# A change to a kernel

A Trainium2 kernel in raw Bass. Each change is traced through the code before it is run; then its result is given, and at the end why.

## The inputs

The reference program's inputs, by name, type and shape:

~~~text
L0_attn_a_x: float32 [4, 1024, 256]
L0_attn_a_norm_w: float32 [256]
L0_attn_a_in_proj_w: float32 [1024, 256]
L0_attn_a_conv_w: float32 [512, 1, 4]
L0_attn_a_conv_b: float32 [512]
L0_attn_a_x_proj_w: float32 [48, 512]
L0_attn_a_dt_proj_w: float32 [512, 16]
L0_attn_a_dt_proj_b: float32 [512]
L0_attn_a_A_log: float32 [512, 16]
L0_attn_a_D_param: float32 [512]
L0_attn_a_out_proj_w: float32 [256, 512]
L0_attn_b_wq: float32 [256, 256]
L0_attn_b_wk: float32 [256, 256]
L0_attn_b_wv: float32 [256, 256]
L0_attn_b_wo: float32 [256, 256]
L0_attn_b_Aq: float32 [256, 8]
L0_attn_b_Bq: float32 [8, 256]
L0_attn_b_Av: float32 [256, 8]
L0_attn_b_Bv: float32 [8, 256]
L0_ffn_fast_b: float32 [16, 16]
L0_ffn_w_fc: float32 [1024, 256]
L0_ffn_w_proj: float32 [256, 1024]
L0_ffn_u: float32 [1024, 16]
L0_ffn_v: float32 [16, 256]
L0_ffn_gate: float32 []
L1_attn_a_W_qkv: float32 [768, 256]
L1_attn_a_b_qkv: float32 [768]
L1_attn_b_ln1_w: float32 [256]
L1_attn_b_ln1_b: float32 [256]
L1_attn_b_q_w: float32 [256, 256]
L1_attn_b_q_b: float32 [256]
L1_attn_b_k_w: float32 [256, 256]
L1_attn_b_k_b: float32 [256]
L1_attn_b_v_w: float32 [256, 256]
L1_attn_b_v_b: float32 [256]
L1_attn_b_o_w: float32 [256, 256]
L1_attn_b_o_b: float32 [256]
L1_attn_b_ln2_w: float32 [256]
L1_attn_b_ln2_b: float32 [256]
L1_attn_b_fc_w: float32 [1024, 256]
L1_attn_b_fc_b: float32 [1024]
L1_attn_b_proj_w: float32 [256, 1024]
L1_attn_b_proj_b: float32 [256]
L1_ffn_gate_w: float32 [256, 8]
L1_ffn_gate_bias: float32 [8]
L1_ffn_w_gate: float32 [8, 256, 128]
L1_ffn_w_up: float32 [8, 256, 128]
L1_ffn_w_down: float32 [8, 128, 256]
L1_ffn_sw_gate: float32 [256, 256]
L1_ffn_sw_up: float32 [256, 256]
L1_ffn_sw_down: float32 [256, 256]
~~~

## The kernel

This version passes the check below. Parts that the changes do not touch are left out, as marked.

~~~python
from contextlib import ExitStack
import numpy as np
import concourse.bass as bass
from concourse import mybir
from concourse.alu_op_type import AluOpType as ALU
F32 = mybir.dt.float32
BF16 = mybir.dt.bfloat16
ACT = mybir.ActivationFunctionType
AX = mybir.AxisListType
P = 128
B, L, D = 4, 1024, 256
T = B * L
TILES = T // P
GT = 4
# ... lines 15 to 27 left out
    def keep(self, name, shape, dt=F32):
        return self.stack.enter_context(self.nc.sbuf_tensor(name, shape, dt))
    def keep_ffn(self, name, shape, dt=F32):
# ... lines 31 to 47 left out
    def sb(self, name, shape, dt=F32):
        return self.stack.enter_context(self.nc.sbuf_tensor(f"{self.stage}_{name}", shape, dt))
    def ps(self, name, shape, dt=F32):
        return self.stack.enter_context(self.nc.psum_tensor(f"{self.stage}_{name}", shape, dt))
    def sem(self, name):
        self.sems.append(self.nc.alloc_semaphore(f"{self.stage}_{name}"))
        return self.sems[-1]
class Norm:
# ... lines 56 to 75 left out
    def moments(self, dve, g):
# ... lines 77 to 79 left out
        dve.sem_inc(self.stats_seen, 1)
# ... lines 81 to 159 left out
def stage_mamba(c):
    nc = c.nc
    bc = nc.dram_tensor("mamba_bc", (2 * NS, T), F32, kind="Internal").ap()
    with Local(c, "mamba") as s:
        banks = s.ps("banks", [P, 8, 512])
# ... lines 165 to 187 left out
        names = ("loaded consts w_ready taps_ready a_ready z_added carry_ready xi_filled xi_copied conv_filled conv_copied u_ready "
                 "z_filled z_copied sz_ready xp_filled xd_ready bc_stored dt_filled abs_ready exp_ready ln_ready relu_ready "
# ... lines 190 to 194 left out
        def sem(n):
            return S[n]
# ... lines 197 to 204 left out
        with nc.Block() as block:
            @block.sync
            def _(sp):
                sp.sem_inc(sem("bc_stored"), START["bc_stored"])
# ... lines 209 to 214 left out
                sp.wait_ge(sem("consts"), 1)
# ... lines 216 to 232 left out
            def _(pe):
# ... lines 234 to 283 left out
                def sums(g, n):
# ... lines 285 to 288 left out
                    pe.matmul(banks[:, SUMS + k % PAIR, :], c.ident[:, :], hc[:, n % RING, :], start=(st == 0), stop=True,
                              skip_group_check=True).then_inc(sem("hc_used"), 1)
# ... lines 291 to 310 left out
                pe.wait_ge(sem("consts"), 2)
# ... lines 312 to 373 left out
            def _(act):
                def front(g, v, n, first=False):
# ... lines 376 to 412 left out
                    if n == EXP_AT:
                        for k in range(CB):
                            act.wait_ge(sem("abs_ready"), g * CB + k + 1)
                            act.activation(ex[:, k, :], ex[:, k, :], ACT.Exp, scale=-1.0).then_inc(sem("exp_ready"), 1)
                    if n == LN_AT:
                        for k in range(CB):
                            act.wait_ge(sem("exp_ready"), g * CB + k + 1)
# ... lines 420 to 454 left out
            def _(dve):
# ... lines 456 to 505 left out
                for n in ("z_added", "h_ready", "hc_ready", "hc_used", "skip_ready", "yg_ready", "out_used", "out_filled",
                          "delta_ready"):
                    dve.sem_inc(sem(n), START[n])
                dve.memset(wdt[:, :], 0.0).then_inc(sem("consts"), 1)
                dve.memset(xd[:, :], 0.0).then_inc(sem("consts"), 1)
# ... lines 511 to 530 left out
def prepare_ffn(c):
# ... lines 532 to 536 left out
    with Local(c, "ffnprep") as s:
# ... lines 538 to 549 left out
        diag = s.sb("diag", [P, KD, P])
# ... lines 551 to 559 left out
        with nc.Block() as block:
# ... lines 561 to 569 left out
            def _(dve):
                done = 0
                def matrix(first, last, n, scaled):
                    nonlocal done
                    for i in range(first, last):
                        dve.tensor_reduce(scale[:, i:i + 1], rows[i][0], AX.X, ALU.add, apply_absolute_value=True).then_inc(step, 1)
# ... lines 576 to 584 left out
                    for i in range(first, last):
                        w, up, _ = rows[i]
                        size, times = (scale[:, i:i + 1], (ALU.mult,)) if scaled else (None, ())
                        dve.tensor_scalar(up, w, half[:, i:i + 1], size, ALU.is_gt, *times).then_inc(step, 1)
                        dve.wait_ge(step, done + 1)
                        dve.tensor_scalar(w, w, nhalf[:, i:i + 1], size, ALU.is_lt, *times).then_inc(step, 1)
# ... lines 591 to 601 left out
                for k in range(KD):
                    dve.tensor_scalar(diag[:, k, :], c.ident[:, :], scale[:, HB + k:HB + k + 1], None, ALU.mult)\
                       .then_inc(diag_ready, 1)
            @block.tensor
            def _(pe):
# ... lines 607 to 612 left out
                for k in range(KD):
                    for n in range(2):
                        for b in range(4):
                            pe.matmul(pw[:, 2 * k + n, b * P:(b + 1) * P], wfc[:, 4 * n + b, k * P:(k + 1) * P],
                                      c.ident[:, :], start=(b == 0), stop=False, skip_group_check=True)
                        mm = pe.matmul(pw[:, 2 * k + n, :], v[:, k * P:(k + 1) * P], ufT[:, n * 512:(n + 1) * 512],
                                       start=False, stop=True, skip_group_check=True)
# ... lines 620 to 629 left out
                for k in range(KD):
                    mm = pe.matmul(psc[:, k * P:(k + 1) * P], ones[:, :], diag[:, k, :], start=True, stop=True)
# ... lines 632 to 645 left out
def stage_ffn(c, name):
    nc = c.nc
    w1T, w2T, w2s = c.prepared["ffn"]
    with Local(c, name) as s:
# ... lines 650 to 659 left out
        y_ready, ys_ready, y_used = s.sem("y_ready"), s.sem("ys_ready"), s.sem("y_used")
# ... lines 661 to 666 left out
        with nc.Block() as block:
            @block.tensor
            def _(pe):
# ... lines 670 to 678 left out
                def down(g, v):
                    pe.wait_ge(lo_ready, g * HB + HB)
                    for j in range(GT):
# ... lines 682 to 687 left out
                        if j % 2 == 1:
                            mm.then_inc(y_ready, 1)
# ... lines 690 to 715 left out
            def _(act):
                def split(g, v):
                    for b in range(HB + 2):
# ... lines 719 to 723 left out
                        if 1 <= b < HB + 1:
                            act.wait_ge(h_ready, g * HB + b)
                            if b == 1 and not (isinstance(g, int) and g < 2):
                                act.wait_ge(y_ready, g * 2 - 2)
# ... lines 728 to 738 left out
            def _(dve):
                def split(g, v):
                    for b in range(HB + 2):
# ... lines 742 to 753 left out
                        if b >= 2:
                            dve.wait_ge(mid_ready, g * HB + b - 1)
                            if b == 2 and not (isinstance(g, int) and g < 2):
                                dve.wait_ge(y_ready, g * 2 - 2)
                            dve.tensor_tensor(hs[:, v, b - 2, 2, :], rest[:, (b - 2) % HR, :], hs[:, v, b - 2, 1, :],
                                              ALU.subtract).then_inc(lo_ready, 1)
                def add(g):
                    for i in range(2):
                        dve.wait_ge(y_ready, g * 2 + i + 1)
                        if not (isinstance(g, int) and g == 0):
                            dve.wait_ge(y_used, g * 2 + i - 1)
                        dve.tensor_tensor(ys[:, i, :], yp[:, 2 * i:2 * i + 2, :].rearrange("p a n -> p (a n)"),
                                          w2s[:, :, :].rearrange("p a n -> p (a n)"), ALU.mult).then_inc(ys_ready, 1)
                    for i in range(2):
                        dve.wait_ge(ys_ready, g * 2 + i + 1)
                        pair = c.x_pair(g * 2 + i)
                        dve.tensor_tensor(pair, ys[:, i, :], pair, ALU.add).then_inc(y_used, 1)
# ... lines 771 to 794 left out
                add(G - 1)
AH, AD = 16, 16
PARTS = 6
KS = PARTS * AD
KM = KS + 2
Q_TILES = L // P
HG = 4
QUADS = AH // HG
VP = 32
BLOCKS = 2 * QUADS
STEPS = tuple((kt, max(kt * P, half * 512), (half + 1) * 512 - max(kt * P, half * 512))
              for half in range(2) for kt in range((half + 1) * GT))
CHUNKS = tuple((qt, at, min(512, (qt + 1) * P - at)) for qt in range(Q_TILES) for at in range(0, (qt + 1) * P, 512))
PER = len(STEPS)
KSTEPS = QUADS * PER
LEAD = PER
SLOTS = 3
LORA_SCALE = 4.0
LORA_R = 8
def stage_attn(c):
    nc = c.nc
    with Local(c, "attn") as s:
        banks = s.ps("banks", [P, 8, 512])
        norm = Norm(c, s, trp=banks[:, 0:2, :])
        w = s.sb("w", [P, KD, 3 * D])
        wo = s.sb("wo", [P, KD, D])
        rope = s.sb("rope", [P, Q_TILES, 2, AD])
        causal = s.sb("causal", [P, 3, P], BF16)
        ra = s.sb("ra", [P, 2, 2 * AH, AD])
        rb = s.sb("rb", [P, 2, 2 * AH, AD])
        rr = s.sb("r", [P, 2, 2, 2 * AH, AD])
        r, r1 = rr[:, 0], rr[:, 1]
        causal32 = ra[:, 0, 0:3 * P // AD, :].rearrange("p a d -> p (a d)").rearrange("p (i n) -> p i n", n=P)
        loraA, loraB = (rb[0:LORA_R, i].rearrange("p a d -> p (a d)").rearrange("p (i n) -> p i n", n=D) for i in range(2))
        stk = s.sb("stk", [P, 4, 2 * AH, KM], BF16)
        qT = s.sb("qT", [KM, 2, AH, 512], BF16)
        kT = s.sb("kT", [KM, AH, L], BF16)
        v = s.sb("v", [P, Q_TILES, AH, AD])
        vh = s.sb("vh", [P, 2, HG, Q_TILES, VP])
        mp = s.sb("mp", [P, 2, HG, GT, 2])
        nm = s.sb("nm", [P, 2, HG * GT])
        nmb = s.sb("nmb", [P, 2, 2, HG * GT], BF16)
        nmT = s.sb("nmT", [2 * HG * GT, 2, P], BF16)
# ... lines 838 to 849 stand in the diff
        START = {"qp_used": 2, "p3_ready": 2, "r_ready": 2, "r1_ready": 2, "evac_act": 1, "evac_dve": 1, "ring_used": 16,
                 "exp_ready": SLOTS, "pv_done": 2 + 2 * PER, "vh_ready": 1, "ov_ready": 2, "m_loaded": 32, "oT_ready": 1, "y_used": 1}
        bf = [banks[:, i, :].bitcast(BF16).rearrange("p (h n) -> p h n", n=P) for i in range(8)]
        LAST = Q_TILES + 2
        def block_of(step):
            return step // PER * 2 + (step % PER >= GT), step % PER in (0, GT), step % PER in (GT - 1, PER - 1)
        def starts(n):
            return n // 2 * PER + n % 2 * GT
        def max_at(n):
            return starts(n + 1) - LEAD
        def turn_at(n):
            return starts(n + 1) + 2
        AT, items = {}, 0
        for step in range(-LEAD, KSTEPS + 3):
            for j in range(HG):
                if step + LEAD < KSTEPS:
                    AT["chunk", step + LEAD, j] = items
                    items += 1
                for n in range(BLOCKS):
                    if j == 1 and step == max_at(n):
                        AT["max", n] = items
                        items += 1
            for n in range(BLOCKS):
                if step == turn_at(n):
                    AT["turn", n] = items
                    items += 1
        RING = items
        with nc.Block() as block:
            @block.sync
            def _(sp):
                sp.sem_inc(sem("m_loaded"), START["m_loaded"])
                for i, n in enumerate(("attn_wq", "attn_wk", "attn_wv")):
                    sp.dma_start(w[:, :, i * D:(i + 1) * D], c.ins[n].rearrange("(k p) n -> p k n", p=P)).then_inc(sem("loaded"), 16)
                sp.dma_start(wo[:, :, :], c.ins["attn_wo"].rearrange("(k p) n -> p k n", p=P)).then_inc(sem("loaded"), 16)
                for i, n in enumerate("qv"):
                    sp.dma_start(loraA[:, i, :], c.ins[f"attn_A{n}T"]).then_inc(sem("loaded"), 16)
                    sp.dma_start(loraB[:, i, :], c.ins[f"attn_B{n}"]).then_inc(sem("loaded"), 16)
                sp.dma_start(rope[:, :, :, :].rearrange("p t a d -> p t (a d)"), c.ins["rope"]).then_inc(sem("loaded"), 16)
                sp.dma_start(causal32[:, :, :], c.ins["causal"]).then_inc(sem("loaded"), 16)
                with sp.Fori(0, B) as b:
                    for n in range(BLOCKS):
                        sp.wait_ge(sem("ring_used"), b * RING + AT["max", n] + 1 + START["ring_used"])
                        sp.dma_start(qT[KS:KM, n % 2, n // 2 * HG:n // 2 * HG + HG, :].rearrange("a h n -> a (h n)"), nmT[:, n % 2, :])\
                          .then_inc(sem("m_loaded"), 16)
            @block.tensor
            def _(pe):
                def project(b, t):
                    at, j = 2 + 2 * (t % 2), t % GT
                    pe.wait_ge(sem("qp_used"), b * Q_TILES + t + 1)
                    for n, size, bank in ((0, 512, at), (512, 256, at + 1)):
                        for k in range(KD):
                            mm = pe.matmul(banks[:, bank, 0:size], norm.xT[:, k, j * P:(j + 1) * P], w[:, k, n:n + size],
                                           start=(k == 0), stop=(k == KD - 1))
                    mm.then_inc(sem("qkv_filled"), 1)
                def stack_transposes(b, t):
                    T0 = b * Q_TILES + t
                    pe.wait_ge(sem("p3_ready"), T0 + 3)
                    pe.wait_ge(sem("dup_ready"), T0 + 1)
                    for i in range(4):
                        if i == 0:
                            pe.wait_ge(sem("evac_act"), T0 * 3 + 1)
                        if i == 2:
                            pe.wait_ge(sem("evac_act"), T0 * 3 + 2)
                        if i == 3:
                            pe.wait_ge(sem("evac_dve"), T0 + 2)
                        for n in range(8):
                            mm = pe.transpose(bf[6 + i % 2][0:KM, n, :], stk[:, t % 4, i * 8 + n, :], causal[:, 2, :])
                        mm.then_inc(sem("stT_filled"), 1)
                def slot(b, item):
                    pe.wait_ge(sem("ring_used"), b * RING + AT[item] - SLOTS + 1 + START["ring_used"])
                    return AT[item] % SLOTS
                def scores_q(b, m, j):
# ... lines 922 to 934 stand in the diff
                    kt, at, size = STEPS[step % PER]
                    if first and j == 0:
                        pe.wait_ge(sem("m_loaded"), (b * BLOCKS + n) * 16 + 16 + START["m_loaded"])
                    pe.wait_ge(sem("exp_ready"), b * (KSTEPS * HG) + step * HG + j + 1)
                    diag, bank = at == kt * P, SLOTS + (step * HG + j) % SLOTS
                    mm = pe.matmul(banks[:, bank, 0:size], kT[:, h, kt * P:(kt + 1) * P], qT[:, n % 2, h, at - n % 2 * 512:at - n % 2 * 512 + size],
                                   start=True, stop=not diag, skip_group_check=True)
                    if diag:
                        mm = pe.matmul(banks[:, bank, 0:P], causal[:, 2, :], causal[:, 1, :],
                                       start=False, stop=True, skip_group_check=True)
                    mm.then_inc(sem("st_filled"), 1)
                def values(b, step):
                    n, first, last = block_of(step)
                    half, q = n % 2, n // 2
                    kt, at, size = STEPS[step % PER]
                    pe.wait_ge(sem("exp_ready"), b * (KSTEPS * HG) + step * HG + HG + START["exp_ready"])
                    if first:
                        pe.wait_ge(sem("vh_ready"), b * QUADS + q + 1 + START["vh_ready"])
                        pe.wait_ge(sem("ov_ready"), b * BLOCKS + n + 1)
                    for j in range(HG):
                        mm = pe.matmul(banks[j * VP:(j + 1) * VP, 6 + half, at - half * 512:at - half * 512 + size],
                                       vh[:, q % 2, j, kt, :], probs[step % 2][:, j, 0:size], start=first, stop=last,
                                       skip_group_check=True)
                    mm.then_inc(sem("pv_done"), 1)
                def max_transpose(b, n):
                    at_ring = slot(b, ("max", n))
                    pe.wait_ge(sem("m_ready"), b * BLOCKS + n + 1)
                    pe.transpose(bf[at_ring][0:2 * HG * GT, 0, :], nmb[:, n % 2, :, :].rearrange("p a q -> p (a q)"),
                                 causal[:, 2, :]).then_inc(sem("ring_filled"), 1)
                def turn(b, n):
                    at_ring = slot(b, ("turn", n))
                    pe.wait_ge(sem("ov_ready"), b * BLOCKS + n + 1 + START["ov_ready"])
                    for t in range(GT):
                        mm = pe.transpose(banks[:, at_ring, t * P:(t + 1) * P],
                                          ov[:, n % 2 * 512 + t * P:n % 2 * 512 + (t + 1) * P], c.ident[:, :])
                    mm.then_inc(sem("ring_filled"), 1)
                def heads(b):
                    for step in range(-LEAD, KSTEPS + 3):
                        for j in range(HG):
                            if 0 <= step < KSTEPS:
                                scores_k(b, step, j)
                            if step + LEAD < KSTEPS:
                                scores_q(b, step + LEAD, j)
                            for n in range(BLOCKS):
# ... lines 979 to 985 left out
                pe.sem_inc(sem("pv_done"), START["pv_done"])
# ... lines 987 to 993 left out
                pe.wait_ge(sem("consts"), 3)
                with pe.Fori(0, B) as b:
                    pe.wait_ge(sem("ring_used"), b * RING + START["ring_used"])
                    pe.wait_ge(sem("ov_ready"), b * BLOCKS + START["ov_ready"])
                    pe.wait_ge(sem("exp_ready"), b * (KSTEPS * HG) + START["exp_ready"])
                    pe.wait_ge(sem("y_used"), b * 2 + 1)
                    for t in range(-1, LAST):
                        if t + 1 < Q_TILES:
                            if (t + 1) % GT == 0:
                                g = b * 2 + (t + 1) // GT
                                if t + 1 == 0:
                                    pe.wait_ge(sem("oT_ready"), b * (2 * KD) + 1)
# ... lines 1006 to 1016 left out
                    pe.wait_ge(sem("ring_used"), b * RING + RING + START["ring_used"])
                    pe.wait_ge(sem("oT_ready"), b * (2 * KD) + 1)
                    for u in range(2):
# ... lines 1020 to 1023 left out
                        mm.then_inc(sem("oT_filled"), 1)
                    for u in range(2):
                        pe.wait_ge(sem("oT_ready"), (b * 2 + u) * KD + KD + 1)
# ... lines 1027 to 1030 left out
                        mm.then_inc(sem("y_ready"), 1)
            @block.gpsimd
            def _(pool):
                norm.pool_prologue(pool)
                pool.sem_inc(sem("r_ready"), START["r_ready"])
                pool.sem_inc(sem("vh_ready"), START["vh_ready"])
                def sequence(b, last=False):
                    norm.power(pool, b * 2 + 1)
                    for t in range(Q_TILES + 1):
# ... lines 1040 to 1044 left out
                        if t >= 1:
                            m = t - 1
                            st = stk[:, m % 4, :, 0:KS].rearrange("p h (a d) -> p h a d", d=AD)
                            pool.wait_ge(sem("p1_ready"), b * Q_TILES + m + 1)
                            pool.sem_inc(sem("parts_seen"), 1)
# ... lines 1050 to 1053 left out
                    pool.sem_inc(sem("parts_seen"), 1)
                    for q in range(QUADS):
                        pool.wait_ge(sem("pv_done"), b * KSTEPS + (q - 1) * PER + START["pv_done"])
                        pool.sem_inc(sem("parts_seen"), 1)
                        pool.tensor_copy(vh[:, q % 2, :, :, 0:AD],
                                         v[:, :, q * HG:(q + 1) * HG, :].rearrange("p t h d -> p h t d"))\
                            .then_inc(sem("vh_ready"), 1)
# ... lines 1061 to 1067 left out
            def _(act):
                def evac(b, t, i):
                    act.wait_ge(sem("stT_filled"), (b * Q_TILES + t) * 4 + i + 1)
                    rows = KS if i < 2 else KM
                    heads8 = slice(i % 2 * 8, i % 2 * 8 + 8)
                    if i < 2:
                        dst = qT[0:rows, t // GT, heads8, t % GT * P:(t % GT + 1) * P]
                    else:
                        dst = kT[0:rows, heads8, t * P:(t + 1) * P]
# ... lines 1077 to 1086 left out
                def exps(b, step, j):
                    size = STEPS[step % PER][2]
                    act.wait_ge(sem("st_filled"), b * (KSTEPS * HG) + step * HG + j + 1)
                    if j == 0:
                        act.wait_ge(sem("pv_done"), b * KSTEPS + step - 1 + START["pv_done"])
                    act.activation(probs[step % 2][:, j, 0:size], banks[:, SLOTS + (step * HG + j) % SLOTS, 0:size], ACT.Exp, scale=AD ** -0.5)\
                       .then_inc(sem("exp_ready"), 1)
                def copy_sums(b, n):
                    act.wait_ge(sem("pv_done"), b * KSTEPS + starts(n + 1) + START["pv_done"])
                    turned = AT["turn", n - 2] if n >= 2 else AT["turn", n + BLOCKS - 2] - RING
                    act.wait_ge(sem("ring_used"), b * RING + turned + 1 + START["ring_used"])
                    act.copy(ov[:, n % 2 * 512:(n % 2 + 1) * 512], banks[:, 6 + n % 2, :]).then_inc(sem("ov_ready"), 1)
# ... lines 1099 to 1106 left out
                for n in ("evac_act", "exp_ready", "oT_ready", "ov_ready"):
                    act.sem_inc(sem(n), START[n])
                act.wait_ge(sem("loaded"), 16 * 10)
                act.copy(causal[:, :, :], causal32[:, :, :]).then_inc(sem("consts"), 1)
                with act.Fori(0, B) as b:
# ... lines 1112 to 1123 left out
                        if t >= 2:
                            evac(b, t - 2, 2)
                            evac(b, t - 2, 3)
                    heads(b)
                    for u in range(2):
                        act.wait_ge(sem("oT_filled"), b * 2 + u + 1)
                        for k in range(KD):
                            act.copy(oT[u][:, k, :], banks[:, 6 * u + k, :]).then_inc(sem("oT_ready"), 1)
            @block.vector
            def _(dve):
                def rotate(b, t):
                    T0 = b * Q_TILES + t
                    at = 2 + 2 * (t % 2)
                    dve.wait_ge(sem("qkv_filled"), T0 + 1)
                    dve.wait_ge(sem("r_ready"), T0 + 1)
                    qk = banks[:, at, :].rearrange("p (h d) -> p h d", d=AD)
                    qk2 = banks[:, at, :].rearrange("p (h d two) -> p h d two", d=AD // 2, two=2)
                    rb2 = rb[:, t % 2].rearrange("p h (d two) -> p h d two", two=2)
                    sn = rope[:, t, 1, :].rearrange("p (d two) -> p d two", two=2)
                    dve.tensor_tensor(ra[:, t % 2], qk, rope[:, t, 0, :].unsqueeze(1).to_broadcast((P, 2 * AH, AD)), ALU.mult)
                    for e in range(2):
                        last = dve.tensor_tensor(rb2[:, :, :, e], qk2[:, :, :, 1 - e],
                                                 sn[:, :, e].unsqueeze(1).to_broadcast((P, 2 * AH, AD // 2)), ALU.mult)
                    last.then_inc(sem("roped"), 1)
                    if t == 0:
                        dve.wait_ge(sem("vh_ready"), b * QUADS + START["vh_ready"])
                    dve.tensor_copy(v[:, t, :, :], banks[:, at + 1, 0:D].rearrange("p (h d) -> p h d", d=AD))\
                       .then_inc(sem("qp_used"), 1)
                def remainder(b, t):
                    dve.wait_ge(sem("p1_ready"), b * Q_TILES + t + 1)
                    dve.wait_ge(sem("p3_ready"), b * Q_TILES + t + 1)
                    dve.tensor_tensor(r1[:, t % 2], r[:, t % 2], stk[:, t % 4, :, 0:AD], ALU.subtract).then_inc(sem("r1_ready"), 1)
                def third_part(b, t):
                    dve.wait_ge(sem("p2_ready"), b * Q_TILES + t + 1)
                    st, rr = stk[:, t % 4], r1[:, t % 2]
                    dve.tensor_copy(st[:, AH:, 5 * AD:6 * AD], st[:, AH:, 0:AD])
                    dve.tensor_copy(st[:, 0:AH, 3 * AD:4 * AD], st[:, 0:AH, 4 * AD:5 * AD])
                    dve.tensor_copy(st[:, AH:, AD:2 * AD], st[:, AH:, 4 * AD:5 * AD])
                    dve.tensor_tensor(st[:, 0:AH, 5 * AD:6 * AD], rr[:, 0:AH], st[:, 0:AH, 4 * AD:5 * AD], ALU.subtract)
                    dve.tensor_tensor(st[:, AH:, 2 * AD:3 * AD], rr[:, AH:], st[:, AH:, 4 * AD:5 * AD], ALU.subtract)\
                       .then_inc(sem("p3_ready"), 1)
                def evac(b, t):
                    dve.wait_ge(sem("stT_filled"), (b * Q_TILES + t) * 4 + 2)
                    dve.tensor_copy(qT[0:KS, t // GT, 8:16, t % GT * P:(t % GT + 1) * P], bf[7][0:KS, :, :]).then_inc(sem("evac_dve"), 1)
# ... lines 1168 to 1176 stand in the diff
                    dve.tensor_reduce(nm[:, half, :], mp[:, half, :, :, :].rearrange("p j q c -> p (j q) c"), AX.X, ALU.max,
                                      negate=True).then_inc(sem("max_ready"), 1)
                    dve.wait_ge(sem("max_ready"), N0 + 1)
                    dve.tensor_copy(nmb[:, half, 0, :], nm[:, half, :]).then_inc(sem("part_ready"), 1)
                    dve.wait_ge(sem("part_ready"), N0 + 1)
                    dve.tensor_tensor(nmb[:, half, 1, :], nm[:, half, :], nmb[:, half, 0, :], ALU.subtract).then_inc(sem("m_ready"), 1)
                def copy_max(b, n):
                    item = AT["max", n]
                    dve.wait_ge(sem("ring_filled"), b * RING + item + 1)
                    dve.wait_ge(sem("m_loaded"), (b * BLOCKS + n) * 16)
                    dve.tensor_copy(nmT[:, n % 2, :], bf[item % SLOTS][0:2 * HG * GT, 0, :]).then_inc(sem("ring_used"), 1)
                def normalise(b, n):
                    q, half, item = n // 2, n % 2, AT["turn", n]
                    dve.wait_ge(sem("ring_filled"), b * RING + item + 1)
                    oo = banks[:, item % SLOTS, :].rearrange("p (t j d) -> p t j d", j=HG, d=VP)
                    dve.reciprocal(rec[:, half, :, :], oo[:, :, :, AD]).then_inc(sem("rec_ready"), 1)
                    dve.wait_ge(sem("rec_ready"), b * BLOCKS + n + 1)
                    dve.tensor_tensor(o[:, half * GT:half * GT + GT, q * (HG * AD):(q + 1) * (HG * AD)].rearrange("p t (j d) -> p t j d", d=AD),
                                      oo[:, :, :, 0:AD], rec[:, half, :, :].unsqueeze(3).to_broadcast((P, GT, HG, AD)), ALU.mult)\
                       .then_inc(sem("ring_used"), 1)
                def heads(b):
                    for step in range(-LEAD, KSTEPS + 3):
                        for j in range(HG):
                            if step + LEAD < KSTEPS:
                                chunk_max(b, step + LEAD, j)
                            for n in range(BLOCKS):
                                if j == HG - 1 and step + 1 == max_at(n):
                                    block_max(b, n)
                                if j == 1 and step == max_at(n):
                                    copy_max(b, n)
                        for n in range(BLOCKS):
                            if step == turn_at(n):
                                normalise(b, n)
                for n in ("qp_used", "p3_ready", "r1_ready", "evac_dve", "ring_used", "y_used"):
                    dve.sem_inc(sem(n), START[n])
                dve.memset(stk[:, :, :, KS:KM], 1.0).then_inc(sem("consts"), 1)
                dve.memset(vh[:, :, :, :, :], 0.0).then_inc(sem("zeroed"), 1)
# ... lines 1214 to 1220 stand in the diff
                        dve.scalar_tensor_tensor(w[:, k, n * D:(n + 1) * D], banks[:, i, k * D:(k + 1) * D], LORA_SCALE,
                                                 w[:, k, n * D:(n + 1) * D], ALU.mult, ALU.add).then_inc(sem("w_ready"), 1)
                def sequence(b, last=False):
                    norm.moments(dve, b * 2 + 1)
                    norm.normalise(dve, b * 2 + 1)
                    for t in range(LAST):
                        if t < Q_TILES:
                            rotate(b, t)
                        if t >= 2:
                            evac(b, t - 2)
                        if 1 <= t <= Q_TILES:
                            remainder(b, t - 1)
                            third_part(b, t - 1)
                    heads(b)
                    if not last:
                        norm.moments(dve, b * 2 + 2)
                        norm.normalise(dve, b * 2 + 2)
                    for u in range(2):
                        dve.wait_ge(sem("y_ready"), b * 2 + u + 1)
                        at = c.x[:, bass.ds((b * 2 + u) * GT * D, GT * D)]
                        dve.tensor_tensor(at, banks[:, 2 + 2 * u:4 + 2 * u, :].rearrange("p a n -> p (a n)"), at, ALU.add)\
                           .then_inc(sem("y_used"), 1)
                norm.moments(dve, 0)
                norm.normalise(dve, 0, first=True)
                with dve.Fori(0, B - 1) as b:
                    sequence(b)
                sequence(B - 1, last=True)
NH, HDIM = 16, 16
SEQ = B
LIN_SCALE = HDIM ** -0.5 * SEQ ** -0.5
def stage_lin(c):
    nc = c.nc
    with Local(c, "lin") as s:
        norm = Norm(c, s, tile=lambda g, j: j * G + g)
        wT = s.sb("wT", [P, KD, 3 * D])
        bias = s.sb("bias", [P, 3 * D])
        qkv = s.sb("qkv", [P, 2, SEQ, 3, D])
        score = s.sb("score", [P, SEQ, SEQ * NH])
        qk = s.sb("qk", [P, 2, SEQ * D])
        pv = s.sb("pv", [P, SEQ, SEQ * D])
        qp = s.ps("qp", [P, 2, 1024])
        yp = s.ps("yp", [P, SEQ, D])
        loaded, qkv_filled, qkv_copied, biased = s.sem("loaded"), s.sem("qkv_filled"), s.sem("qkv_copied"), s.sem("biased")
        suffix_ready, qk_ready, score_ready = s.sem("suffix_ready"), s.sem("qk_ready"), s.sem("score_ready")
        pv_ready, y_ready, y_used = s.sem("pv_ready"), s.sem("y_ready"), s.sem("y_used")
# ... lines 1266 to 1275 left out
        with nc.Block() as block:
# ... lines 1277 to 1282 left out
            def _(pe):
                def project(g):
                    pe.wait_ge(norm.xT_ready, g * KD + KD)
                    for j in range(SEQ):
                        pe.wait_ge(qkv_copied, g * SEQ + j + 1)
                        for n, size in ((0, 512), (512, 256)):
                            for k in range(KD):
                                mm = pe.matmul(qp[:, j % 2, n:n + size], norm.xT[:, k, j * P:(j + 1) * P],
                                               wT[:, k, n:n + size], start=(k == 0), stop=(k == KD - 1))
                        mm.then_inc(qkv_filled, 1)
                def sums(g, first=False):
                    for q in range(SEQ):
                        pe.wait_ge(pv_ready, g * SEQ + q + 1 + PV)
                        if q % 2 == 0 and not first:
                            pe.wait_ge(y_used, g * 2 - 1 + q // 2)
# ... lines 1298 to 1300 left out
                        if q % 2 == 1:
                            mm.then_inc(y_ready, 1)
# ... lines 1303 to 1336 left out
            def _(act):
# ... lines 1338 to 1346 left out
                act.sem_inc(qkv_copied, COPIED)
                walk(act, group)
            @block.vector
            def _(dve):
                def scores(g, slot, first=False):
                    dve.wait_ge(suffix_ready, g * 3 + 3)
                    for q in range(SEQ + 1):
# ... lines 1354 to 1359 left out
                        if q > 0:
                            dve.wait_ge(qk_ready, g * SEQ + q)
                            dve.tensor_reduce(score[:, q - 1, :], qk[:, (q - 1) % 2, :].rearrange("p (m d) -> p m d", d=HDIM),
                                              AX.X, ALU.add).then_inc(score_ready, 1)
                def products(g, slot, first=False):
                    dve.wait_ge(score_ready, g * SEQ + SEQ)
                    if not first:
                        dve.wait_ge(y_ready, g * 2)
# ... lines 1368 to 1374 left out
                def add(g):
                    for i in range(2):
                        dve.wait_ge(y_ready, g * 2 + i + 1)
                        at = x4[:, 2 * i:2 * i + 2, bass.ds(g * D, D)]
                        dve.scalar_tensor_tensor(at, yp[:, 2 * i:2 * i + 2, :], LIN_SCALE, at, ALU.mult,
                                                 ALU.add).then_inc(y_used, 1)
# ... lines 1381 to 1389 left out
                dve.sem_inc(pv_ready, PV)
# ... lines 1391 to 1398 left out
SB_ = 2
# ... lines 1400 to 1410 left out
FAR = -3e38
# ... lines 1412 to 1445 left out
def stage_moe(c, name, out=None):
# ... lines 1447 to 1451 left out
    with Local(c, name) as s:
# ... lines 1453 to 1484 left out
        which = s.sb("which", [1, SLOT_TILES])
# ... lines 1486 to 1500 left out
        y_ready, added = s.sem("y_ready"), s.sem("added")
# ... lines 1502 to 1513 left out
        with ExitStack() as banks:
# ... lines 1515 to 1526 left out
            with nc.Block() as block:
# ... lines 1528 to 1587 left out
                def _(pe):
# ... lines 1589 to 1597 left out
                    def logits(n):
                        pe.wait_ge(xT_ready, (n + 1) * STRIPS * KD)
                        for k in range(KD):
                            for i in range(STRIPS):
                                mm = pe.matmul(logp[n][i * EW:(i + 1) * EW, :], wr[:, k, :], xT_at(k, (n * STRIPS + i) * GN, GN),
                                               start=(k == 0), stop=(k == KD - 1), skip_group_check=True)
# ... lines 1604 to 1609 left out
                    def up(n):
                        g, b, to = n // SB_, n % SB_, units[n % 2]
# ... lines 1612 to 1615 left out
                        for i in range(2):
                            for k in range(KD):
                                mm = pe.matmul(to[:, i, :], ws[:, k, i, b, :], xT_at(k, g * GN, GN), start=(k == 0), stop=(k == KD - 1))
                        mm.then_inc(up_filled, 1)
                    def down(g):
                        pe.wait_ge(prod_ready, g * SB_ + SB_)
                        for j in range(GT):
# ... lines 1623 to 1627 left out
                            if j % 2 == 1:
                                mm.then_inc(y_ready, 1)
# ... lines 1630 to 1677 left out
                    def weights_at(rnd):
                        _, at = nc.values_load_multi_w_load_instructions(
                            tab[0:1, :, :, :].rearrange("p r i n -> p (r i n)")[:, bass.ds(rnd * 2 * XRING, 2 * XRING)],
                            engines=[mybir.EngineType.PE], min_val=0, max_val=(E - 1) * WE, skip_runtime_bounds_check_because="one to eight ranges begin at or before a tile")
# ... lines 1682 to 1758 left out
                def _(dve):
# ... lines 1760 to 1776 left out
                    def product(n):
                        dve.wait_ge(silu_ready, n + 1)
                        if n >= 2 * SB_ and n % 2 == 0:
                            dve.wait_ge(y_ready, n - 2)
                        dve.tensor_tensor(hs[:, n // SB_ % 2, n % SB_, :], units[n % 2][:, 1, :], sg[:, n % 2, :], ALU.mult).then_inc(prod_ready, 1)
                    def add(g):
                        for i in range(2):
                            dve.wait_ge(y_ready, g * 2 + i + 1)
# ... lines 1785 to 1791 left out
                    def top2(v, n, to, left, same, top):
                        by = order[:, 0:n].unsqueeze(1).to_broadcast((P, TILES, n))
                        spread = top.unsqueeze(2).to_broadcast((P, TILES, n))
                        for i in range(TOP_K):
                            step(dve.tensor_reduce(top, v, AX.X, ALU.max))
                            step(dve.tensor_tensor(same, v, spread, ALU.is_equal))
                            step(dve.tensor_tensor(same, same, by, ALU.mult))
                            step(dve.tensor_reduce(top, same, AX.X, ALU.max))
                            step(dve.tensor_tensor(to[:, i, :, :], same, spread, ALU.is_equal))
                            if i == 0:
                                step(dve.scalar_tensor_tensor(left, to[:, 0, :, :], FAR, v, ALU.mult, ALU.add))
                                v = left
                    def groups():
# ... lines 1805 to 1807 left out
                        step(dve.tensor_reduce(pair[:, :, :], pairs, AX.X, ALU.add))
# ... lines 1809 to 1816 left out
                    def places():
                        dve.wait_ge(counted, 1)
                        flat_upto, flat_slot = (t[:, :, :].rearrange("p e t -> p (e t)") for t in (upto, slot))
                        step(dve.tensor_reduce(TOTAL, rcp[:, 1, :].rearrange("p (e t) -> p e t", t=TILES), AX.X, ALU.add))
                        step(dve.tensor_tensor(over[:, :, :], starts[:, 0:TILES].unsqueeze(1).to_broadcast((P, E, TILES)),
                                               TOTAL.unsqueeze(2).to_broadcast((P, E, TILES)), ALU.is_lt))
                        step(dve.tensor_reduce(MORE, over[:, :, :], AX.X, ALU.add))
# ... lines 1824 to 1830 left out
                        for i in range(TOP_K):
                            step(dve.tensor_tensor(val[:, i, :, :], slot[:, :, :].rearrange("p e t -> p t e"), hot[:, i, :, :], ALU.mult))
                            step(dve.tensor_reduce(place[:, i, :], val[:, i, :, :], AX.X, ALU.add))
                            dve.tensor_copy(idx[:, i, :], place[:, i, :]).then_inc(idx_ready, 1)
                    def table():
# ... lines 1836 to 1840 left out
                        step(dve.tensor_reduce(which[:, :], past[:, :, :], AX.X, ALU.add))
                        by_round = which[:, :].rearrange("p (r n) -> p r n", n=XRING)
                        for to, src in ((tab[:, 0:ROUNDS, 0, :], by_round), (tab[:, 0:ROUNDS, 1, Y_LAG:], by_round[:, :, 0:XRING - Y_LAG]),
                                        (tab[:, 1:ROUNDS + 1, 1, 0:Y_LAG], by_round[:, :, XRING - Y_LAG:])):
                            dve.tensor_scalar(to, src, -1.0, float(WE), ALU.add, ALU.mult).then_inc(tab_ready, 1)
                    def weights():
                        for i in range(TOP_K):
                            step(dve.tensor_tensor(val[:, i, :, :], sfc[:, :, :], hot[:, i, :, :], ALU.mult))
                            step(dve.tensor_reduce(w[:, i, :], val[:, i, :, :], AX.X, ALU.add))
# ... lines 1850 to 1919 left out
QUADS_M = 4
# ... lines 1921 to 1923 left out
def mix_project(c, z, scr, stored, rows, cleared):
    nc = c.nc
    with Local(c, "mixA") as s:
# ... lines 1927 to 1950 left out
        qkv_filled, qkv_biased, low_ready, exp_ready, qkv_ready = (s.sem("qkv_filled"), s.sem("qkv_biased"), s.sem("low_ready"),
                                                                   s.sem("exp_ready"), s.sem("qkv_ready"))
        with nc.Block() as block:
# ... lines 1954 to 1984 left out
            def _(pe):
                def project(g, slot, first=False):
                    pe.wait_ge(norm.xT_ready, g * KD + KD)
                    for j in range(GT):
                        if not (first and j < 2):
                            pe.wait_ge(qkv_biased, g * GT + j - 1)
                        for n, size in ((0, 512), (512, 256)):
                            for k in range(KD):
                                mm = pe.matmul(qp[:, j % 2, n:n + size], xT[:, slot, k, j * P:(j + 1) * P],
                                               w[:, k, n:n + size], start=(k == 0), stop=(k == KD - 1))
# ... lines 1995 to 2000 left out
                for n, size in ((0, 512), (512, 256)):
                    for k in range(KD):
                        mm = pe.matmul(qp[:, 0, n:n + size], ln[:, k, 1:2].to_broadcast((P, P)), w[:, k, n:n + size],
# ... lines 2004 to 2024 left out
            def _(act):
# ... lines 2026 to 2033 left out
                def exps(g):
                    for j in range(GT):
                        act.wait_ge(low_ready, g * GT + j + 1)
                        act.activation(expo[:, j, :], expo[:, j, :], ACT.Exp).then_inc(exp_ready, 1)
# ... lines 2038 to 2054 left out
            def _(dve):
# ... lines 2056 to 2067 left out
                def moments(g, slot):
# ... lines 2069 to 2072 left out
                    dve.sem_inc(rejoined, 1)
# ... lines 2074 to 2088 left out
                def elu(g, slot):
                    for j in range(GT):
                        dve.wait_ge(exp_ready, g * GT + j + 1)
# ... lines 2092 to 2128 left out
def mix_heads(c, scr, scr_o, stored_o, rows, fw):
    nc = c.nc
    qk, v, mask, mask_loaded, loaded = rows
    with Local(c, "mixB") as s:
        ROUNDS_M = 2 * NHALF
        kT = s.sb("kT", [P, 2, QUADS_M, P])
        qT = s.sb("qT", [P, 2, QUADS_M, P])
# ... lines 2136 to 2145 left out
        s_filled, s_ready, ov_filled, ov_ready = s.sem("s_filled"), s.sem("s_ready"), s.sem("ov_filled"), s.sem("ov_ready")
        o_filled, rec_ready, o_ready = s.sem("o_filled"), s.sem("rec_ready"), s.sem("o_ready")
# ... lines 2148 to 2158 left out
        with nc.Block() as block:
# ... lines 2160 to 2178 left out
            def _(pe):
                def turn(m, i, first=False):
# ... lines 2181 to 2183 left out
                    for to, col, filled, ready in ((ktp, MD, kt_filled, kt_ready), (qtp, 0, qt_filled, qt_ready)):
                        if not (first and i == 0):
                            pe.wait_ge(ready, r)
                        for q in range(QUADS_M):
                            mm = pe.transpose(to[:, q, :], qk[:, slot, (at + QUAD * q) * STRIP + col:(at + QUAD * q) * STRIP + col + P], c.ident[:, :])
                        mm.then_inc(filled, 1)
                def scores(m, i, first=False):
# ... lines 2191 to 2195 left out
                    for q in range(QUADS_M):
                        for j in range(QUAD):
                            mm = pe.matmul(sp_[:, j, q, :], kT[j * STRIP:j * STRIP + MD, i % 2, q, :],
                                           qT[j * STRIP:j * STRIP + MD, i % 2, q, :], start=True, stop=True)
                    mm.then_inc(s_filled, 1)
                def values(m, i, first=False):
# ... lines 2202 to 2204 left out
                    if not (first and i == 0):
                        pe.wait_ge(ov_ready, r)
# ... lines 2207 to 2211 left out
                def turn_back(m, i, first=False):
                    r = m * 2 * SLOTS_M + i
                    pe.wait_ge(ov_ready, r + 1)
# ... lines 2215 to 2233 left out
            def _(act):
                def turned(m, i, first=False):
                    r = m * 2 * SLOTS_M + i
                    for to, frm, filled, ready in ((kT, ktp, kt_filled, kt_ready), (qT, qtp, qt_filled, qt_ready)):
# ... lines 2238 to 2240 left out
                        act.copy(to[:, i % 2, :, :].rearrange("p q n -> p (q n)"),
                                 frm[:, :, :].rearrange("p q n -> p (q n)")).then_inc(ready, 1)
                def values(m, i, first=False):
# ... lines 2244 to 2247 left out
                    act.copy(ovT[:, i % 2, :, :].rearrange("p q n -> p (q n)"),
                             ovp[:, :, :].rearrange("p q n -> p (q n)")).then_inc(ov_ready, 1)
# ... lines 2250 to 2258 left out
            def _(dve):
# ... lines 2260 to 2267 left out
                def normalise(m, i, first=False):
# ... lines 2269 to 2273 left out
                    dve.reciprocal(rec[:, i % 2, :], op[:, :, MD]).then_inc(rec_ready, 1)
                    dve.wait_ge(rec_ready, r + 1)
# ... lines 2276 to 2284 left out
def mix_finish(c, z, scr_o, fw):
    nc = c.nc
    with Local(c, "mixC") as s:
# ... lines 2288 to 2297 left out
        ot_used, oT_ready, a_ready, za_step = s.sem("ot_used"), s.sem("oT_ready"), s.sem("a_ready"), s.sem("za_step")
        xb_ready = s.sem("xb_ready")
        h_filled, h_ready, y_ready, y_used = s.sem("h_filled"), s.sem("h_ready"), s.sem("y_ready"), s.sem("y_used")
# ... lines 2301 to 2303 left out
        with nc.Block() as block:
# ... lines 2305 to 2320 left out
            def _(pe):
# ... lines 2322 to 2329 left out
                def project(g):
                    pe.wait_ge(oT_ready, g * KD + KD)
                    for j in range(GT):
                        if j % 2 == 0 and not (isinstance(g, int) and g < 2):
                            pe.wait_ge(y_used, g * 2 - 3 + j // 2)
# ... lines 2335 to 2338 left out
                def normed(g):
                    pe.wait_ge(oT_ready, g * KD + KD)
                    norm.transposes(pe, g, first=True)
                def group(g, first=False, last=False):
# ... lines 2343 to 2355 left out
                    for j in range(GT):
                        if j % 2 == 0:
                            if last:
                                pe.wait_ge(y_used, g * 2 - 1 + j // 2)
# ... lines 2360 to 2364 left out
                        if j % 2 == 1:
                            mm.then_inc(y_ready, 1)
# ... lines 2367 to 2384 left out
            def _(act):
                def turned(g, first=False):
# ... lines 2387 to 2389 left out
                    for k in range(KD):
                        act.copy(oT[:, k, :], trp[:, k, :]).then_inc(oT_ready, 1)
                def group(g, first=False, last=False):
# ... lines 2393 to 2396 left out
                    for b in range(HB):
# ... lines 2398 to 2400 left out
                        if b == 0 and not first:
                            act.wait_ge(y_ready, g * 2)
# ... lines 2403 to 2410 left out
            def _(dve):
                def attend(g, first=False):
# ... lines 2413 to 2425 left out
                    dve.sem_inc(norm.stats_seen, 1)
# ... lines 2427 to 2436 left out
                def add(g):
# ... lines 2438 to 2442 left out
                    for i in range(2):
                        dve.wait_ge(y_ready, g * 2 + i + 1)
                        at = c.x_pair(g * 2 + i)
                        dve.tensor_tensor(at, flat(yp[:, 2 * i:2 * i + 2, :]), at, ALU.add).then_inc(y_used, 1)
# ... lines 2447 to 2502 left out
def host_constants():
# ... lines 2504 to 2509 left out
    later = np.triu(np.full((P, P), -1e9, np.float32), k=1)
    out["causal"] = np.stack([later, later.T, np.eye(P, dtype=np.float32)], axis=1)
# ... lines 2512 to 2573 left out
~~~

## The check

Each version is built for the chip and then run in the instruction-level simulator with its race detector on. The run must end, and the outputs must be finite and agree with the reference within bounds. A version can fail by a data race, a semaphore race, a deadlock, NaN or inf, wrong values, a read of memory that it has not written, or a refusal by the build. The simulator fills memory that was never written with NaN and refuses most reads of bytes that still belong to an earlier tile.

## Change 1, to the kernel above

~~~diff
--- before.py
+++ after.py
@@ -838,12 +838,13 @@
         probs = (s.sb("probs", [P, HG, 512])[:, :, :],
                  rr[:, :, :, :, :].rearrange("p i t a d -> p (i t a d)").rearrange("p (j n) -> p j n", n=512))
         ov = ra[:, :, :, :].rearrange("p a h d -> p (a h d)")
+        later = s.sb("later", [P, 512])
         rec = s.sb("rec", [P, 2, GT, HG])
         o = s.sb("o", [P, Q_TILES, D])
         oT = (r.rearrange("p a h d -> p (a h d)").rearrange("p (k n) -> p k n", k=KD), rb[:, :, :, :].rearrange("p a h d -> p (a h d)").rearrange("p (k n) -> p k n", k=KD))
         names = ("loaded lora_filled w_ready qkv_filled qp_used roped r_ready p1_ready r1_ready p2_ready p3_ready dup_ready "
                  "stT_filled evac_act evac_dve ring_filled ring_used max_ready part_ready m_ready "
-                 "m_loaded st_filled exp_ready pv_done vh_ready ov_ready rec_ready oT_filled oT_ready y_ready y_used consts zeroed parts_seen")
+                 "m_loaded st_filled exp_ready pv_done vh_ready ov_ready rec_ready oT_filled oT_ready y_ready y_used consts zeroed parts_seen diag_seen causal_at_end")
         S = {n: s.sem(n) for n in names.split()}
         def sem(n):
             return S[n]
@@ -922,13 +923,8 @@
                     at_ring = slot(b, ("chunk", m, j))
                     h = m // PER * HG + j
                     qt, at, size = CHUNKS[m % PER]
-                    diag = at + size == (qt + 1) * P
-                    mm = pe.matmul(banks[:, at_ring, 0:size], qT[0:KS, qt // GT, h, qt % GT * P:(qt % GT + 1) * P],
-                                   kT[0:KS, h, at:at + size], start=True, stop=not diag, skip_group_check=True)
-                    if diag:
-                        mm = pe.matmul(banks[:, at_ring, size - P:size], causal[:, 2, :], causal[:, 0, :],
-                                       start=False, stop=True, skip_group_check=True)
-                    mm.then_inc(sem("ring_filled"), 1)
+                    pe.matmul(banks[:, at_ring, 0:size], qT[0:KS, qt // GT, h, qt % GT * P:(qt % GT + 1) * P],
+                              kT[0:KS, h, at:at + size], start=True, stop=True).then_inc(sem("ring_filled"), 1)
                 def scores_k(b, step, j):
                     n, first, _ = block_of(step)
                     h = step // PER * HG + j
@@ -1168,9 +1164,14 @@
                 def chunk_max(b, m, j):
                     qt, at, size = CHUNKS[m % PER]
                     item = AT["chunk", m, j]
+                    to = mp[:, qt // GT, j, qt % GT, at // 512:at // 512 + 1]
                     dve.wait_ge(sem("ring_filled"), b * RING + item + 1)
-                    dve.tensor_reduce(mp[:, qt // GT, j, qt % GT, at // 512:at // 512 + 1], banks[:, item % SLOTS, 0:size], AX.X,
-                                      ALU.max).then_inc(sem("ring_used"), 1)
+                    if at + size == (qt + 1) * P:
+                        dve.sem_inc(sem("diag_seen"), 1)
+                        dve.tensor_tensor_reduce(banks[:, item % SLOTS, 0:size], banks[:, item % SLOTS, 0:size], later[:, 512 - size:512], 1.0, -3e38,
+                                                 ALU.add, ALU.max, to).then_inc(sem("ring_used"), 1)
+                    else:
+                        dve.tensor_reduce(to, banks[:, item % SLOTS, 0:size], AX.X, ALU.max).then_inc(sem("ring_used"), 1)
                 def block_max(b, n):
                     half, N0 = n % 2, b * BLOCKS + n
                     dve.wait_ge(sem("ring_used"), b * RING + AT["chunk", starts(n + 1) - 1, HG - 1] + 1 + START["ring_used"])
@@ -1214,7 +1215,10 @@
                 dve.wait_ge(sem("zeroed"), 1)
                 dve.memset(vh[:, :, :, :, AD:AD + 1], 1.0)
                 dve.memset(mp[:, :, :, :, :], -3e38).then_inc(sem("consts"), 1)
+                dve.memset(later[:, 0:512 - P], 0.0)
                 dve.wait_ge(sem("loaded"), 16 * 10)
+                dve.tensor_copy(later[:, 512 - P:512], causal32[:, 0, :]).then_inc(sem("causal_at_end"), 1)
+                dve.wait_ge(sem("causal_at_end"), 1)
                 dve.wait_ge(sem("lora_filled"), 1)
                 for i, n in ((0, 0), (1, 2)):
                     for k in range(KD):
~~~

### Trace

**Step 1. The diff, hunk by hunk.**
- Hunk 1 adds SBUF tensor `later` [128, 512] fp32 (2048 bytes per partition) and semaphores `diag_seen`, `causal_at_end`.
- Hunk 2 (`scores_q`) removes the identity-times-`causal[:, 0, :]` matmul, makes the score matmul `start=True, stop=True`, and drops `skip_group_check`. It touches ring banks 0 to 2 and `ring_filled`.
- Hunk 3 (`chunk_max`) has a diagonal chunk use `tensor_tensor_reduce`, in place on the ring bank, with `later`, the accumulator going to `mp`. Other chunks keep `tensor_reduce`.
- Hunk 4 (DVE prologue) zeroes `later[:, 0:384]`, copies `causal32[:, 0, :]` into `later[:, 384:512]`, and waits on `causal_at_end`.

**Step 2. Space and names.** `later` adds 2 KiB. The printed attention tensors come to about 147 KiB, but the kept tensors and those of `Norm` are left out, so the total cannot be formed. The reuse of `ra`, `rb` and `rr` shows that room was considered, so some risk stays open. Both semaphore names are in `names.split()`, so `sem(...)` finds them. The host's `later` is a local of another function.

**Step 3. Who fills `later` before it is read?** `dve.memset(later[:, 0:512 - P], 0.0)` fills columns 0 to 383 and the copy fills 384 to 511, which is all 512. The copy's source arrives by DMA. The SP queue issues three weights, `wo`, four LoRA loads, `rope` and `causal32`: 10 DMAs, 160 increments. `dve.wait_ge(sem("loaded"), 16 * 10)` stands before the copy, and 160 is reached only when all ten have landed.

Is the read in `chunk_max` ordered after both writes? The copy's own completion is awaited at `causal_at_end`. The memset carries no increment, but it precedes the copy on the same queue, which the Trainium skill describes as strict FIFO for VectorE. Strict FIFO alone does not make a same-engine read-after-write safe, as that skill warns. Here, though, a completion wait on a later instruction, many further instructions and the `ring_filled` wait lie in between. The memset cannot still be writing when the first chunk is reduced.

**Step 4. Is `causal32` overwritten before the copy reads it?** It lives in `ra[:, 0, 0:24, :]`. `rotate` writes `ra` later on the same DVE queue, after `causal_at_end` is met. `ov`, also in `ra`, is written by ACT in `copy_sums`, which needs `pv_done` from heads, themselves downstream of `rotate`. `act.copy(causal...)` only reads it. The copy is safe. The new wait is met by the instruction just before it, so no cycle forms with `lora_filled`.

**Step 5. Is the mask the same?** Old: identity as stationary operand and `causal[:, 0, :]` moving gave `later[q, k]` added at columns `size - P:size`. The host sets -1e9 where k > q. New: `later[:, 512 - size:512]` has length `size`, with its last 128 columns holding the same table and zeros before.
- First trip, qt=0: chunk (0, 0, 128), slice 384:512, mask only.
- Middle, qt=3: (3, 0, 512), slice 0:512, 384 zeros then mask.
- qt=4: (4, 0, 512) has 512 ≠ 640, so it takes the plain reduce; (4, 512, 128) is diagonal.
- Last, qt=7: (7, 512, 512) has 1024 = 1024, diagonal, slice 0:512.

The condition equals the removed `diag`. The mask is now fp32 instead of bf16, and -1e9 dominates either way. The maximum is over `scores * 1 + mask`, starting from -3e38, so every row's diagonal entry keeps it finite.

**Step 6. Operands of the new instruction.** in0 is PSUM, in1 is SBUF, and the output is PSUM fp32. The skill allows VectorE only one tensor input from PSUM and wants 4-byte writes there, and both hold. Input and output are the identical access pattern, one element at a time; a PSUM operand rules out the 2-port mode that splits a pattern in halves, so in-place writing does not overtake reading. `to` is [128, 1] fp32 in SBUF, the same slice that `tensor_reduce` wrote. Does the positional order (scale, scalar, op0, op1, accumulator) fit the builder? The printed code has no second visible use, so this is unproved, though 1.0, -3e38, `ALU.add`, `ALU.max`, `to` read consistently.

**Step 7. Ring accounting with a DVE write in the bank.** Each chunk still increments `ring_filled` once and `ring_used` once. PE reuses slot `AT % 3` after `ring_used >= b*RING + AT - 3 + 1 + 16`, which counts items 0 to AT-3, so item AT-3 has been consumed, its in-place write included. For AT=3 in batch 0 the wait is 17: the initial 16 plus item 0. For item AT = 100 it is 114, items 0 to 97. The DVE starts only at `ring_filled >= b*RING + item + 1`, when PE has finished that bank. ACT reads banks 3 to 5 in `exps`, so it does not meet ring banks 0 to 2. At the end of a batch PE waits `b*RING + RING + 16`, covering the last item.

The skill says VectorE writes leave the `has_written` bits alone, and the next score matmul on that bank has `start=True`, so the masked data are not accumulated onto.

**Step 8. `mp` into `block_max`.** For n=0 the last chunk is index `starts(1) - 1` = 3, a diagonal one, j=3; `block_max` waits for its `ring_used` increment. An accumulator op counts as two instructions by the skill; the printed lines give one `then_inc` on the whole call, so the increment is taken to cover `to`. For n=1 the last is chunk 11, also diagonal, with the same wait. The entries for absent second chunks keep the memset's -3e38.

**Step 9. `diag_seen` and the removed flag.** `diag_seen` rises 8·4·4·4 = 512 times and nothing waits on it, so no wait can be met wrongly. It follows `wait_ge(ring_filled)` on the same queue, so that wait still precedes the reduce. Can the group check now object to `scores_q`? Each matmul is now opened and closed in one instruction. `project` closes with k = KD-1, and the transposes in the ring are single operations. No printed line leaves a group open in banks 0 to 2.

**Step 10. Weighing.** No printed fault was found. The riskiest new access is the DVE's in-place write to the ring bank, closed by `slot`'s `ring_used` wait and `ring_filled`. What remains open is the unseen space total and the argument order of the new call. The forecast is a pass.

Verdict before the run: it passes the check (chance of passing: 83 in 100).

### Result

The version passed the check. It also gave the right result on a Trainium2 chip.

## Why change 1 passed

A near version failed with a data race:

~~~text
RaceCondition: Single-core race (core 0)
WRITE(attn_masked_scores) without proper synchronization with prior op WRITE(attn_masked_scores) which is DVE instruction #1722, but this WRITE is only synchronized with DVE instructions through #1721.
[cut]
~~~

From that version to this one:

~~~diff
--- before.py
+++ after.py
@@ -840,5 +840,4 @@
         ov = ra[:, :, :, :].rearrange("p a h d -> p (a h d)")
         later = s.sb("later", [P, 512])
-        masked_scores = s.sb("masked_scores", [P, 512], BF16)
         rec = s.sb("rec", [P, 2, GT, HG])
         o = s.sb("o", [P, Q_TILES, D])
@@ -1170,5 +1169,5 @@
                     if at + size == (qt + 1) * P:
                         dve.sem_inc(sem("diag_seen"), 1)
-                        dve.tensor_tensor_reduce(masked_scores[:, 0:size], banks[:, item % SLOTS, 0:size], later[:, 512 - size:512], 1.0, -3e38,
+                        dve.tensor_tensor_reduce(banks[:, item % SLOTS, 0:size], banks[:, item % SLOTS, 0:size], later[:, 512 - size:512], 1.0, -3e38,
                                                  ALU.add, ALU.max, to).then_inc(sem("ring_used"), 1)
                     else:
~~~

The change makes each diagonal chunk write a full-width output, `tensor_tensor_reduce`'s first operand. The next diagonal chunk follows on the same DVE queue, so the risk is two such writes to one place with no completion wait between them.

In this version the output is `banks[:, item % SLOTS, 0:size]`. The next write to that bank is three items later. Before filling it, PE passes `pe.wait_ge(sem("ring_used"), b * RING + AT[item] - SLOTS + 1 + START["ring_used"])`, which needs item-3's `ring_used` increment. DVE then waits for PE's `ring_filled`. Completion of the older DVE write is thus carried to the newer one. Items 0, 1 and 2 use banks 0, 1 and 2; item 3 waits for 17.

The near version sent the output to one `masked_scores`. Item 1 overwrites what item 0 wrote, while the ring only orders items three apart. The message says this: the prior write is #1722, the new one is synchronized through #1721. That the pair is two consecutive diagonal chunks is likely; the message does not name the items. The rule that same-queue order is not enough comes from the message; the ring distance comes from the code. The near version's behaviour on a chip is not run.

The trace in hindsight. The forecast was right. Step 7 decided it: it counted that `item AT-3 has been consumed, its in-place write included`, which orders the successive writes to one bank; it did not consider a single shared output.

Step 7 is too wide in "so it does not meet ring banks 0 to 2": for u = 0, `act.copy(oT[u][:, k, :], banks[:, 6 * u + k, :])` reads banks 0 and 1. The end-of-batch `ring_used` wait, which the step also cites, orders that read.

The other counts hold: 17, 114, 160, 512, and 147 KiB before `later`.

The argument order (step 6), the increment covering `to` (step 8) and the space left open in step 2 rested on guesses or left-out lines. The pass settles that the kernel builds and fits, and that the call takes its arguments in this order and gives a maximum good enough for correct outputs.

To carry over. When a reduction on VectorE gains a full-width output that nobody reads, check which wait orders successive writes to that output: a ring slot inherits the ring's wait, while one shared scratch tile is ordered by nothing but the queue unless a wait that proves the earlier write's completion, or an explicit drain, lies between its writes.
